# A change to a kernel

A Trainium2 kernel in raw Bass. Each change is traced through the code before it is run; then its result is given, and at the end why.

## The inputs

The reference program's inputs, by name, type and shape:

~~~text
x: float32 [64, 64, 256]
cond_256: float32 [64, 64]
L0_cond_norm_w: float32 [256, 64]
L0_cond_up_w: float32 [2048, 256]
L0_cond_down_w: float32 [256, 1024]
L1_cond_attn_gamma_w: float32 [256, 64]
L1_cond_attn_beta_w: float32 [256, 64]
L1_cond_W_q: float32 [256, 256]
L1_cond_W_k: float32 [256, 256]
L1_cond_W_v: float32 [256, 256]
L1_cond_W_o: float32 [256, 256]
L1_cond_attn_alpha_w: float32 [256, 64]
L1_cond_ffn_gamma_w: float32 [256, 64]
L1_cond_ffn_beta_w: float32 [256, 64]
L1_cond_gate_w: float32 [1024, 256]
L1_cond_hidden_w: float32 [1024, 256]
L1_cond_out_w: float32 [256, 1024]
L1_cond_out_b: float32 [256]
L1_cond_ffn_alpha_w: float32 [256, 64]
L2_cond_Wd: float32 [128, 256]
L2_cond_bd: float32 [128]
L2_cond_Wu: float32 [256, 128]
L2_cond_bu: float32 [256]
L2_cond_Wdd: float32 [32768, 64]
L2_cond_bdd: float32 [32768]
L2_cond_Wdu: float32 [32768, 64]
L2_cond_bdu: float32 [32768]
L3_cond_weight: float32 [256]
L3_cond_bias: float32 [256]
L3_cond_lin_w: float32 [256, 64]
L3_cond_lin_b: float32 [256]
~~~

## The kernel

This version passes the check below. Parts that the changes do not touch are left out, as marked.

~~~python
from contextlib import ExitStack
import numpy as np
import concourse.bass as bass
from concourse import mybir
F32 = mybir.dt.float32
F32R = mybir.dt.float32r
BF16 = mybir.dt.bfloat16
ALU = mybir.AluOpType
ACT = mybir.ActivationFunctionType
AX = mybir.AxisListType
P = 128
B, L, D = 64, 64, 256
TOKENS = B * L
HALVES = D // P
CB = 8
T = CB * L
CHUNKS = TOKENS // T
# ... lines 18 to 34 left out
def build(nc, xT, condT, condW, vecs, mask, genW, upT, downT, qkvoT, ffT, outT, out):
    ctx = ExitStack()
    with ctx:
        def sb(stack, name, shape, dt=F32):
            return stack.enter_context(nc.sbuf_tensor(name, shape, dt))
        def sem(name):
            return ctx.enter_context(nc.semaphore(name))
        bank = [ctx.enter_context(nc.psum_tensor(f"bank{i}", [P, 512], F32)) for i in range(4)]
# ... lines 43 to 54 left out
        parity = sb(ctx, "parity", [P, 2])
        raw_a = sb(ctx, "raw_a", [P, 2 * 2048])
# ... lines 57 to 70 left out
        def setup():
            w = ExitStack()
            with w:
# ... lines 74 to 89 left out
                with nc.Block() as block:
                    @block.sync
                    def _(sp):
                        for dst, src in ((cT[0:COND], condT), (cT[COND:P], condT), (cW[:], condW), (vec[:], vecs), (parity[:], mask)):
                            sp.dma_start(dst, src).then_inc(small_in, 16)
                        sp.dma_start(x[:, :, 0:T], xTh[:, :, 0:T]).then_inc(x_in[0], 16)
                        sp.dma_start(raw_a[:].rearrange("p (k n) -> p k n", k=2), upT).then_inc(raw_ready, 16)
                        for h in range(2):
                            for j in range(2):
                                sp.dma_start(cin[h * GSTAGES:(h + 1) * GSTAGES, j], genW[GK - 1 - j, :, h]).then_inc(base_in, 16)
                        sp.dma_start(x[:, :, T:2 * T], xTh[:, :, T:2 * T]).then_inc(x_in[1], 16)
                        sp.dma_start(raw_b[:].rearrange("p (k n) -> p k n", k=8), downT).then_inc(down_in, 16)
                        for c in range(2, CHUNKS):
                            sp.dma_start(x[:, :, span(c, T)], xTh[:, :, span(c, T)]).then_inc(x_in[2], 16)
                        sp.wait_ge(c_ready, 6)
# ... lines 105 to 107 left out
                        sp.wait_ge(base_sent, 32)
# ... lines 109 to 125 left out
                    def _(dve):
                        nc.vector.memset(hsd[:], 0.0).then_inc(hs_ready, 1)
                        nc.vector.memset(ones[:], 1.0).then_inc(set_dve, 1)
                        nc.vector.memset(mean1[:], 1.0 / D).then_inc(set_dve, 1)
# ... lines 130 to 134 left out
                        for h in range(2):
                            at = slice(h * COND, (h + 1) * COND)
                            nc.vector.tensor_scalar(hsd[at, at], cT[at], 0.1, None, ALU.mult).then_inc(hs_ready, 1)
# ... lines 138 to 143 left out
                        nc.vector.tensor_tensor(w2[:], vec[:, WEIGHT, :], vec[:, WEIGHT, :], ALU.mult).then_inc(cv_dve, 1)
                        for h in range(HALVES):
                            nc.vector.tensor_scalar(cv[:, SHIFT3, h], cv[:, SHIFT3, h], vec[:, BIAS, h:h + 1],
                                                    vec[:, WEIGHT, h:h + 1], ALU.add, ALU.mult).then_inc(cv_dve, 1)
# ... lines 148 to 159 left out
                        nc.vector.scalar_tensor_tensor(out=cs[:], in0=cin[:, 1], scalar=0.1, in1=cin[:, 0],
                                                       op0=ALU.mult, op1=ALU.add).then_inc(c_ready, 1)
                        for i in range(3):
                            dve.wait_ge(c_ready, 2 * i + 1)
                            nc.vector.tensor_copy(c3[:, i], cs[:]).then_inc(c_ready, 1)
                            if i < 2:
                                dve.wait_ge(c_ready, 2 * i + 2)
                                nc.vector.tensor_tensor(cs[:], cs[:], c3[:, i], ALU.subtract).then_inc(c_ready, 1)
                        norm0.dve_lo(dve, 0, 0)
                    @block.scalar
                    def _(act):
# ... lines 171 to 181 left out
                        split_weights(act, None, raw_a[:], up_hi, up_lo, by_tile, uph_ready, upl_ready)
# ... lines 183 to 200 left out
        class InverseRoot:
            def __init__(self, s, name, eps, ms, ms_ready, used, shared=None):
                self.eps, self.ms, self.ms_ready, self.used = eps, ms, ms_ready, used
                self.base = 0
                if shared is not None:
# ... lines 206 to 217 left out
            def act_read(self, act, c, first=False):
# ... lines 219 to 222 left out
                nc.scalar.activation(self.mse[:], self.ms, ACT.Identity, bias=self.eps[:, 1:2], scale=0.5).then_inc(self.y0_ready, 1)
            def act_root(self, act, c):
                at = self.base + c
                act.wait_ge(self.y0_ready, at * 3 + 1)
                nc.scalar.activation(self.y0[:], self.mse[:], ACT.Abs_reciprocal_sqrt, scale=2.0).then_inc(self.y0_ready, 1)
                act.wait_ge(self.y0_ready, at * 3 + 2)
                nc.scalar.activation(self.y15[:], self.y0[:], ACT.Copy, scale=1.5).then_inc(self.y0_ready, 1)
            def pool_newton(self, pool, c, first=False):
                at = self.base + c
                pool.wait_ge(self.y0_ready, at * 3 + 3)
                nc.gpsimd.tensor_tensor(self.nt[:], self.mse[:], self.y0[:], ALU.mult).then_inc(self.newton, 1)
                for step in (1, 2):
                    pool.wait_ge(self.newton, at * 4 + step)
                    nc.gpsimd.tensor_tensor(self.nt[:], self.nt[:], self.y0[:], ALU.mult).then_inc(self.newton, 1)
# ... lines 237 to 239 left out
                nc.gpsimd.tensor_tensor(self.rinv[:], self.y15[:], self.nt[:], ALU.subtract).then_inc(self.newton, 1)
        class Norm(InverseRoot):
            def __init__(self, s, name, gamma, beta, ms_bank, shared=None, base=0, n_base=0):
                self.gamma, self.beta = gamma, beta
                self.xr_ready = sem(name + "_xr_ready") if shared is None else shared.xr_ready
                ms_ready = sem(name + "_ms_ready") if shared is None else shared.ms_ready
                InverseRoot.__init__(self, s, name, eps6, ms_bank, ms_ready, self.xr_ready, shared)
                self.base, self.n_base = base, n_base
                if shared is not None:
                    self.sq, self.sqs, self.n, self.hi, self.lo = shared.sq, shared.sqs, shared.n, shared.hi, shared.lo
# ... lines 250 to 255 left out
                self.hi = sb(s, name + "_hi", [P, 2, HALVES, T], F32R)
                self.lo = sb(s, name + "_lo", [P, 2, HALVES, T], F32R)
# ... lines 258 to 262 left out
            def next_layer(self, gamma, beta, ms_bank):
                return Norm(ctx, "norm", gamma, beta, ms_bank, self, self.base + CHUNKS, self.normed(CHUNKS - 1))
# ... lines 265 to 280 left out
            def dve_scale(self, dve, c, first=False):
# ... lines 282 to 285 left out
                nc.vector.tensor_tensor(self.n[:], x[:, :, span(c, T)], over_second(self.rinv[:], HALVES),
                                        ALU.mult).then_inc(self.xr_ready, 1)
            def pool_gamma(self, pool, c):
                pool.wait_ge(self.xr_ready, self.base + c + 1)
                n4 = self.n[:].rearrange("p h (b t) -> p h b t", b=CB)
                nc.gpsimd.tensor_tensor(n4, n4, over_tokens(cv[:, self.gamma, :, span(c, CB)]), ALU.mult).then_inc(self.n_ready, 1)
                if self.beta is not None:
                    pool.wait_ge(self.n_ready, self.n_base + c * 2 + 1)
                    nc.gpsimd.tensor_tensor(n4, n4, over_tokens(cv[:, self.beta, :, span(c, CB)]), ALU.add).then_inc(self.n_ready, 1)
            def normed(self, c):
                return self.n_base + (c + 1) * (1 if self.beta is None else 2)
            def act_hi(self, act, c, par):
                act.wait_ge(self.n_ready, self.normed(c))
                nc.scalar.activation(self.hi[:, par], self.n[:], ACT.Copy).then_inc(self.hi_ready, 1)
            def pool_lo(self, pool, c, par):
                pool.wait_ge(self.hi_ready, self.base + c + 1)
                nc.gpsimd.tensor_tensor(self.lo[:, par], self.n[:], self.hi[:, par].bitcast(F32),
                                        ALU.subtract).then_inc(self.lo_ready, 1)
            def dve_lo(self, dve, c, par):
                dve.wait_ge(self.hi_ready, self.base + c + 1)
                nc.vector.tensor_tensor(self.lo[:, par], self.n[:], self.hi[:, par].bitcast(F32),
                                        ALU.subtract).then_inc(self.lo_ready, 1)
            def pe_ready(self, pe, c):
                pe.wait_ge(self.lo_ready, self.base + c + 1)
        def product(out_, w_hi, w_lo, hi, lo, start, stop):
            nc.tensor.matmul(out_, w_hi, hi, start=start, stop=False)
            nc.tensor.matmul(out_, w_hi, lo, start=False, stop=False)
            return nc.tensor.matmul(out_, w_lo, hi, start=False, stop=stop)
        def split_weights(act, dve, raw, hi, lo, columns, hi_sem, lo_sem, before=0):
            for i, first in enumerate(columns):
                at, to, where = slice(first, first + 512), first // 2048, slice(first % 2048, first % 2048 + 512)
                if act is not None:
                    nc.scalar.activation(hi[to][:, where], raw[:, at], ACT.Copy).then_inc(hi_sem, 1)
# ... lines 319 to 324 stand in the diff
        norm_f = norm_a.next_layer(GAMMA_F, BETA_F, bank[4])
        k0_hi = sb(ctx, "k0_hi", [P, 2048], F32R)
        k0_lo = sb(ctx, "k0_lo", [P, 2048], F32R)
        wh_ready, wl_ready = sem("a_wh"), sem("a_wl")
        layer0_weights = ExitStack()
        up_hi = (k0_hi, sb(layer0_weights, "up_hi", [P, 2048], F32R))
        up_lo = (k0_lo, sb(layer0_weights, "up_lo", [P, 2048], F32R))
        tern = sb(layer0_weights, "tern", [P, 8, D], BF16)
# ... lines 333 to 337 left out
        def layer0():
            s = ExitStack()
            with s:
# ... lines 341 to 379 left out
                def early(c, n):
                    return isinstance(c, int) and c < n
                def norm_of(c):
                    return (early_a, c - CHUNKS) if isinstance(c, int) and c >= CHUNKS else (norm0, c)
                with nc.Block() as block:
                    @block.sync
                    def _(sp):
                        sp.dma_start(raw_a[:, 0:2048].rearrange("p (k n) -> p k n", k=2), qkvoT).then_inc(raw_ready, 16)
                        gen_base = base3.rearrange("h i n -> (h i) n")
                        def load(s, par, first):
                            if not first:
                                sp.wait_ge(gen_psum, s * 2 - 2)
                            for h in range(2):
                                sp.dma_start(gin[h * COND:(h + 1) * COND, par], genW[0:COND, s, h]).then_inc(gin_ready[par], 16)
                            sp.dma_start(gb[:, par], gen_base[:, span(s, GCOLS)]).then_inc(gin_ready[par], 16)
                        def send(s, par):
                            sp.wait_ge(gen_act, s * 2 + 2)
                            sp.dma_start(scratch[:, s], gout[:, par]).then_inc(gout_sent[par], 16)
                        load(0, 0, True)
                        load(1, 1, True)
                        with sp.Fori(1, GSTAGES // 2, 1) as i:
# ... lines 401 to 405 left out
                        sp.wait_ge(raw_ready, 32)
# ... lines 407 to 419 left out
                    def _(act):
# ... lines 421 to 425 left out
                        def generated(c, m):
# ... lines 427 to 433 left out
                            nc.scalar.activation(gout[:, m // 2 % 2, m % 2 * 512:(m % 2 + 1) * 512], bank[5], ACT.Copy).then_inc(gen_act, 1)
                        def it(c, par, what):
# ... lines 436 to 442 stand in the diff
                                if m == 0 and not early(c, 2):
                                    generated(c - 1, 7)
# ... lines 445 to 449 left out
                                if m == (4 if "c" in what else 2) and "p" in what:
# ... lines 451 to 454 left out
                                    nc.scalar.activation(r_sb[:], bank[6], ACT.Copy).then_inc(rs_ready, 1)
                                    nc.scalar.activation(s_sb[:], bank[7], ACT.Copy).then_inc(rs_ready, 1)
# ... lines 457 to 459 left out
                                if m == 5 and "r" in what:
                                    if early(c, 1):
                                        act.wait_ge(x_in[2], 16 * (CHUNKS - 2))
# ... lines 463 to 470 left out
                    def _(dve):
                        def gated(c, par, m):
                            dve.wait_ge(val_ready, c * 8 + m + 1)
                            dve.wait_ge(g_ready, c * 8 + m + 1)
                            nc.vector.tensor_tensor(h[:, par, m], bank[2 * (m % 2) + 1][:], g[:, m % 2], ALU.mult).then_inc(h_ready, 1)
                        def quantize_weights(n):
                            if n == 0:
                                dve.wait_ge(wmean, 1)
                                nc.vector.tensor_scalar(wscale[:, 1:2], bank[5][:, 0:1], 1.0 / FF, 1e-5, ALU.mult, ALU.max).then_inc(wq, 1)
                                dve.wait_ge(wq, 1)
                                nc.vector.reciprocal(wscale[:, 2:3], wscale[:, 1:2]).then_inc(wq, 1)
                                nc.vector.tensor_scalar(wscale[:, 3:4], wscale[:, 1:2], 1.0 / 127.0, None, ALU.mult).then_inc(wq, 1)
                            if n == 1:
                                dve.wait_ge(wq, 3)
                                nc.vector.tensor_scalar(wround, raw_b[:], wscale[:, 2:3], ROUND, ALU.mult, ALU.add).then_inc(wq, 1)
# ... lines 486 to 497 left out
                        def token_scales(c):
# ... lines 499 to 508 left out
                            for i in range(4):
                                nc.vector.tensor_scalar(diag[:, 1, i], ident[:], tok[:, 1, i:i + 1], wscale[:, 3:4],
                                                        ALU.mult, ALU.mult).then_inc(diag_ready, 1)
                            dve.wait_ge(tok_ready, c * 3 + 3)
                            for i in range(4):
                                nc.vector.tensor_scalar(diag[:, 0, i], ident[:], tok[:, 2, i:i + 1], 127.0,
                                                        ALU.mult, ALU.mult).then_inc(diag_ready, 1)
                        def quantize(c, par, i):
                            m2 = slice(2 * i, 2 * i + 2)
# ... lines 518 to 521 left out
                            nc.vector.tensor_tensor(h[:, par, m2], h[:, par, m2], over_second(r_sb[:], 2),
                                                    ALU.mult).then_inc(hr_ready, 1)
                            dve.wait_ge(hr_ready, c * 4 + i + 1)
                            nc.vector.tensor_scalar(q[:, m2], h[:, par, m2], ROUND, -ROUND, ALU.add, ALU.add).then_inc(q_ready, 1)
                        def leave(c):
                            for t in range(HALVES):
                                dve.wait_ge(y_ready, c * 2 + t + 1)
                                nc.vector.tensor_tensor(ys[:, t], bank[6 + t], s_sb[:], ALU.mult).then_inc(ysc_ready, 1)
                                dve.wait_ge(ysc_ready, c * 2 + t + 1)
                                xs = x[:, t, span(c, T)]
                                nc.vector.tensor_tensor(xs, xs, ys[:, t], ALU.add).then_inc(y_done, 1)
                        def it(c, par, what):
# ... lines 534 to 540 stand in the diff
                                if "c" in what:
                                    if m == 0 and "y" in what:
                                        dve.wait_ge(q_ready, c * 4 - 4)
# ... lines 544 to 561 left out
                    def _(pe):
                        def hidden(c, par, m):
# ... lines 564 to 567 left out
                            for off, done, to in ((FF, gate_ready, bank[2 * (m % 2)]), (0, val_ready, bank[2 * (m % 2) + 1])):
                                at = slice(off + m * P, off + (m + 1) * P)
                                for k in range(HALVES):
                                    mm = product(to[:], up_hi[k][:, at], up_lo[k][:, at], norm0.hi[:, par, k],
                                                 norm0.lo[:, par, k], k == 0, k == 1)
                                mm.then_inc(done, 1)
                        def generate(c, m):
                            s_par, half = m // 2 % 2, slice(m % 2 * 512, (m % 2 + 1) * 512)
# ... lines 576 to 624 left out
        def attention():
            s = ExitStack()
            with s:
                early_f = norm_f.by_bank(norm_a.ms)
# ... lines 629 to 637 stand in the diff
                rsm = sb(s, "rsm", [P, 2, 32])
                pT = sb(s, "pT", [P, 2, 2, 4, P], BF16)
                o_hi = sb(s, "o_hi", [P, HALVES, T], F32R)
                o_lo = sb(s, "o_lo", [P, HALVES, T], F32R)
                yt = sb(s, "yt", [P, HALVES, T])
                obank = bank[0]
                def pbank(c, i):
                    return bank[1 + i % 3] if early(c, 1) else bank[1]
# ... lines 646 to 653 stand in the diff
                t_ready, t_hi, t_lo = sem("a_t"), sem("a_thi"), sem("a_tlo")
                o_ready, oh_ready, ol_ready = sem("a_o"), sem("a_oh"), sem("a_ol")
                y_ready, ysc_ready, y_done = sem("a_y"), sem("a_ysc"), sem("a_ydone")
# ... lines 657 to 666 left out
                def norm_of(c):
                    return (early_f, c - CHUNKS) if isinstance(c, int) and c >= CHUNKS else (norm_a, c)
                def early(c, n):
                    return isinstance(c, int) and c < n
                with nc.Block() as block:
                    @block.sync
                    def _(sp):
                        sp.dma_start(raw_a[:].rearrange("p (k n) -> p k n", k=2), ffT).then_inc(raw_ready, 16)
# ... lines 675 to 689 stand in the diff
                            nc.gpsimd.tensor_tensor(pv, pv, over_tokens(rsm[:, half]), ALU.mult).then_inc(snorm, 1)
                        def add_output(c, t):
                            pool.wait_ge(ysc_ready, c * 2 + t + 1)
                            xs = x[:, t, span(c, T)]
                            nc.gpsimd.tensor_tensor(xs, xs, yt[:, t], ALU.add).then_inc(y_done, 1)
                        def it(c, par, what):
# ... lines 696 to 706 left out
                            if "n" in what:
                                n, k = norm_of(c + 2)
                                n.pool_newton(pool, k)
                                n, k = norm_of(c + 2)
# ... lines 711 to 719 stand in the diff
                        def q_part(c, par, t):
                            act.wait_ge(proj, c * 6 + t + 1)
# ... lines 722 to 743 stand in the diff
                            act.wait_ge(ssub, c * 4 + half * 2 + j + 1)
                            at = slice(j * 1024, (j + 1) * 1024)
                            nc.scalar.activation(pr[:, half, at], pr[:, half, at], ACT.Exp).then_inc(sexp, 1)
                        def turned(c, half, i):
                            n = c * 8 + half * 4 + i
                            act.wait_ge(t_ready, n + 1)
                            if not (early(c, 1) and half * 4 + i < 2):
                                act.wait_ge(o_ready, n - 1)
                            nc.scalar.activation(pT[:, 0, i % 2].rearrange("p g n -> p (g n)"), bank[2 + i % 2][:],
                                                 ACT.Copy).then_inc(t_hi, 1)
                        def o_part(c, half):
                            act.wait_ge(o_ready, c * 8 + half * 4 + 4)
                            if not early(c, 1):
                                act.wait_ge(y_ready, c * 2)
                            nc.scalar.activation(o_hi[:, :, half * 256:(half + 1) * 256],
                                                 obank[:].rearrange("p (t n) -> p t n", t=2), ACT.Copy).then_inc(oh_ready, 1)
# ... lines 760 to 769 stand in the diff
                            if "l" in what:
                                n, k = norm_of(c + 1)
                                n.act_hi(act, k, 1 - par)
# ... lines 773 to 791 left out
                                q_part(c + 1, 1 - par, 1)
                            if "p" in what:
                                o_part(c - 1, 0)
# ... lines 795 to 819 stand in the diff
                    @block.vector
                    def _(dve):
                        def q_part(c, par, t):
                            dve.wait_ge(q_hi, c * 2 + t + 1)
# ... lines 824 to 852 stand in the diff
                                                    score[:, 2 * j:2 * j + 2].rearrange("p g (u k) -> p (g u) k", k=L), AX.X,
                                                    ALU.max).then_inc(smax, 1)
                        def shift(c, half, j):
# ... lines 856 to 858 left out
                            nc.vector.tensor_tensor(pr[:, half, j * 1024:(j + 1) * 1024].rearrange("p (u k) -> p u k", k=L),
                                                    score[:, 2 * j:2 * j + 2].rearrange("p g (u k) -> p (g u) k", k=L),
                                                    over_tokens(mxs[:, half, j * 16:(j + 1) * 16]), ALU.subtract).then_inc(ssub, 1)
                        def sums(c, half, j):
                            dve.wait_ge(sexp, c * 4 + half * 2 + j + 1)
                            nc.vector.tensor_reduce(sm[:, half, j * 16:(j + 1) * 16],
                                                    pr[:, half, j * 1024:(j + 1) * 1024].rearrange("p (u k) -> p u k", k=L), AX.X,
# ... lines 866 to 869 left out
                        def turned(c, half, i):
                            dve.wait_ge(t_hi, c * 8 + half * 4 + i + 1)
                            nc.vector.tensor_tensor(pT[:, 1, i % 2].rearrange("p g n -> p (g n)"), bank[2 + i % 2][:],
                                                    pT[:, 0, i % 2].rearrange("p g n -> p (g n)"), ALU.subtract).then_inc(t_lo, 1)
                        def o_part(c, half):
                            dve.wait_ge(oh_ready, c * 2 + half + 1)
                            at = slice(half * 256, (half + 1) * 256)
                            nc.vector.tensor_tensor(o_lo[:, :, at], obank[:].rearrange("p (t n) -> p t n", t=2),
                                                    o_hi[:, :, at].bitcast(F32), ALU.subtract).then_inc(ol_ready, 1)
                        def leave(c, t):
                            dve.wait_ge(y_ready, c * 2 + t + 1)
                            dve.wait_ge(snorm, c * 2 + 2)
                            nc.vector.tensor_tensor(yt[:, t].rearrange("p (b k) -> p b k", b=CB),
                                                    bank[1][:].rearrange("p (b k) -> p b k", b=CB),
                                                    over_tokens(cv[:, ALPHA_A, t, span(c, CB)]), ALU.mult).then_inc(ysc_ready, 1)
                        for t in range(2):
                            q_part(0, 0, t)
                        for t in range(2):
                            k_part(0, 0, t)
                        for j in range(2):
                            v_part(0, j)
                        def it(c, par, what):
# ... lines 892 to 900 left out
                            if "w" in what:
                                leave(c - 2, 1)
                            if "p" in what:
# ... lines 904 to 911 stand in the diff
                                turned(c - 1, 0, 3)
                            if "x" in what:
                                q_part(c + 1, 1 - par, 1)
                            if "c" in what:
                                maxima(c, 0, 0)
                            if "p" in what:
                                o_part(c - 1, 0)
# ... lines 919 to 929 stand in the diff
                            if "c" in what:
                                sums(c, 0, 0)
# ... lines 932 to 935 left out
                            if "x" in what:
                                v_part(c + 1, 0)
                            if "p" in what:
                                turned(c - 1, 1, 3)
                            if "x" in what:
                                v_part(c + 1, 1)
# ... lines 942 to 947 left out
                    def _(pe):
                        def project(c, par, what_, i):
                            to = pbank(c, 2 * what_ + i)
                            if what_ < 2:
                                at = slice(i * P, (i + 1) * P)
                                for k in range(HALVES):
                                    mm = product(to[:], w[0][:, k, what_, at], w[1][:, k, what_, at], norm_a.hi[:, par, k],
                                                 norm_a.lo[:, par, k], k == 0, k == 1)
                            else:
                                for j in range(2):
                                    at = slice((2 * i + j) * P, (2 * i + j + 1) * P)
                                    part = to[:, j * D:(j + 1) * D]
                                    for k in range(HALVES):
                                        mm = product(part, norm_a.hi[:, par, k, at], norm_a.lo[:, par, k, at], w[0][:, k, 2],
# ... lines 962 to 971 left out
                        def project_k(c, par, t):
                            if early(c, 1):
                                if t == 1:
                                    pe.wait_ge(q_lo, 1)
# ... lines 976 to 991 stand in the diff
                        def scores(c, par, half, i):
                            pair, t = i // 2, i % 2
                            if i == 0:
# ... lines 995 to 1001 stand in the diff
                                    b = half * 4 + pair * 2 + e
                                    for g in range(4):
                                        rows = slice(32 * g, 32 * g + 32)
                                        mm = nc.tensor.matmul(
                                            score[e * L:(e + 1) * L, g, pair * 256 + t * P:pair * 256 + (t + 1) * P],
                                            qT[rows, par, pq, t, b * L:(b + 1) * L], kB[rows, par, pk, t, b],
# ... lines 1008 to 1020 left out
                        def weigh(c, par, half, i):
                            pair, t = i // 2, i % 2
                            pe.wait_ge(t_lo, c * 8 + half * 4 + i + 1)
                            if i == 0:
# ... lines 1025 to 1038 stand in the diff
                        def output(c, t, projected):
                            if t == 0:
                                pe.wait_ge(ol_ready, c * 2 + 2)
                                if projected:
                                    pe.wait_ge(v_lo, c * 2 + 6)
                                elif early(c, CHUNKS - 1):
# ... lines 1045 to 1049 left out
                            at = slice(t * P, (t + 1) * P)
# ... lines 1051 to 1059 left out
                        def it(c, par, what):
# ... lines 1061 to 1074 left out
                            if "n" in what:
                                if "w" in what:
                                    pe.wait_ge(ysc_ready, c * 2 - 2)
                                else:
                                    pe.wait_ge(v_lo, c * 2 + 2)
# ... lines 1080 to 1125 left out
        wd = raw_a[:].rearrange("p (c h b n) -> p c h b n", c=2, h=HALVES, b=CB)
        w_ready = [sem("b_w0"), sem("b_w1")]
        def load_generated(sp, c, par):
            rows = scratch.rearrange("(h b) q n -> h b (q n)", h=2)[:, span(c, CB)]
            half = BN * D // 2
            for h in range(2):
                sp.dma_start(wd[:, par, h], rows[h, :, 0:half].rearrange("b (p n) -> p b n", n=BN)).then_inc(w_ready[par], 16)
            for h in range(2):
                sp.dma_start(wu[h * 64:(h + 1) * 64, par],
                             rows[h, :, half:2 * half].rearrange("b (p n) -> p b n", n=D)).then_inc(w_ready[par], 16)
        def feed_forward():
            s = ExitStack()
            with s:
                norm = norm_f
                ff_hi = (k0_hi, sb(s, "ff_hi", [P, 2048], F32R))
                ff_lo = (k0_lo, sb(s, "ff_lo", [P, 2048], F32R))
# ... lines 1142 to 1162 left out
                def early(c, m, n):
                    return isinstance(c, int) and c * 8 + m < n
                with nc.Block() as block:
                    @block.sync
                    def _(sp):
                        sp.wait_ge(fh_ready, 8)
                        sp.wait_ge(fl_ready, 8)
                        for c in range(2):
                            load_generated(sp, c, c)
                        for par in range(2):
                            sp.wait_ge(w_ready[par], 64)
# ... lines 1174 to 1183 left out
                    def _(act):
                        split_weights(act, None, raw_a[:], ff_hi, ff_lo, by_tile, fh_ready, fl_ready)
# ... lines 1186 to 1190 left out
                        def high(c, m):
# ... lines 1192 to 1194 left out
                            nc.scalar.activation(h_hi[:, m % 4], h[:, m % 4], ACT.Copy).then_inc(hh_ready, 1)
                        def it(c, par, what):
                            for m in range(MT):
                                if "c" in what:
                                    silu(c, m)
                                if m == 0 and early(c, 0, 1):
                                    split_weights(act, None, raw_b[:], (out_hi,), (out_lo,), (0, 512, 1024, 1536), fh_ready, fl_ready)
# ... lines 1202 to 1214 left out
                    def _(dve):
                        split_weights(None, dve, raw_a[:], ff_hi, ff_lo, by_tile, fh_ready, fl_ready)
                        def gated(c, m):
# ... lines 1218 to 1222 left out
                            nc.vector.tensor_tensor(h[:, m % 4], bank[2 * (m % 2) + 1][:], g[:, m % 2], ALU.mult).then_inc(h_ready, 1)
                        def low(c, m):
                            dve.wait_ge(hh_ready, c * 8 + m + 1)
                            nc.vector.tensor_tensor(h_lo[:, m % 4], h[:, m % 4], h_hi[:, m % 4].bitcast(F32),
                                                    ALU.subtract).then_inc(hl_ready, 1)
                        def leave(c):
                            dve.wait_ge(used, c * 8 + 8)
                            for t in range(HALVES):
                                nc.vector.scalar_tensor_tensor(
                                    out=ys[:, t].rearrange("p (b k) -> p b k", b=CB), in0=bank[6 + t].rearrange("p (b k) -> p b k", b=CB),
                                    scalar=vec[:, OUT_B, t:t + 1], in1=over_tokens(cv[:, ALPHA_F, t, span(c, CB)]),
                                    op0=ALU.add, op1=ALU.mult).then_inc(ysc_ready, 1)
# ... lines 1235 to 1296 left out
        def bottleneck():
            s = ExitStack()
            with s:
# ... lines 1300 to 1311 left out
                o_ready = sem("b_o")
# ... lines 1313 to 1323 left out
                def early(c, n):
                    return isinstance(c, int) and c < n
                with nc.Block() as block:
                    @block.sync
                    def _(sp):
                        def load(c, par):
                            sp.wait_ge(up_ready, c * 2 - 2)
                            load_generated(sp, c, par)
                        def send(c, par):
                            sp.wait_ge(o_ready, c * 2 + 2)
                            for h in range(HALVES):
                                sp.dma_start(out[h * P:(h + 1) * P, span(c, T)], o[:, par, h]).then_inc(sent[par], 16)
# ... lines 1336 to 1343 left out
                        for par in range(2):
                            sp.wait_ge(sent[par], 16 * CHUNKS)
# ... lines 1346 to 1352 left out
                    def _(act):
                        def take(c, par):
                            if not early(c, 2):
                                act.wait_ge(z_ready, c * 2 - 2)
                            nc.scalar.activation(x_now[:, par], x[:, :, span(c, T)], ACT.Copy).then_inc(xs_ready, 1)
# ... lines 1358 to 1386 left out
                    def _(dve):
                        def it(c, par, what):
                            if "p" in what:
                                dve.wait_ge(mean_ready, c)
                                if not early(c, 3):
                                    dve.wait_ge(o_ready, c * 2 - 4)
                                nc.vector.tensor_tensor(zc[:, 1 - par], z[:, 1 - par], over_second(bank[3][:], HALVES),
                                                        ALU.subtract).then_inc(zc_ready, 1)
                            if "o" in what:
                                dve.wait_ge(root.newton, c * 4 - 4)
                                dve.wait_ge(sq_ready, c - 1)
                                nc.vector.tensor_tensor(zc[:, par], zc[:, par], over_second(root.rinv[:], HALVES), ALU.mult).then_inc(zr_ready, 1)
# ... lines 1399 to 1409 left out
                            if "o" in what:
# ... lines 1411 to 1413 left out
                                for t in range(HALVES):
                                    nc.vector.scalar_tensor_tensor(
                                        out=o[:, par, t].rearrange("p (b k) -> p b k", b=CB),
                                        in0=zc[:, par, t].rearrange("p (b k) -> p b k", b=CB), scalar=w2[:, t:t + 1],
                                        in1=over_tokens(cv[:, SHIFT3, t, span(c - 2, CB)]), op0=ALU.mult, op1=ALU.add).then_inc(o_ready, 1)
# ... lines 1419 to 1500 left out
~~~

## The check

Each version is built for the chip and then run in the instruction-level simulator with its race detector on. The run must end, and the outputs must be finite and agree with the reference within bounds. A version can fail by a data race, a semaphore race, a deadlock, NaN or inf, wrong values, a read of memory that it has not written, or a refusal by the build. The simulator fills memory that was never written with NaN and refuses most reads of bytes that still belong to an earlier tile.

## Change 1, to the kernel above

~~~diff
--- before.py
+++ after.py
@@ -319,6 +319,23 @@
                 if dve is not None:
                     dve.wait_ge(hi_sem, before + i + 1)
                     nc.vector.tensor_tensor(lo[to][:, where], raw[:, at], hi[to][:, where].bitcast(F32), ALU.subtract).then_inc(lo_sem, 1)
+        def by_parity(cols):
+            return cols.rearrange("p (h d j) -> p j h d", h=2, d=16)
+        def split_qkvo(act, dve, raw, hi, lo, hi_sem, lo_sem):
+            for k in range(2):
+                qk, v, o = (slice(k * 1024 + a, k * 1024 + b) for a, b in ((0, 512), (512, 768), (768, 1024)))
+                v_raw = raw[:, v].rearrange("p (j h d) -> p j h d", h=2, d=16)
+                if act is not None:
+                    nc.scalar.activation(hi[:, qk], raw[:, qk], ACT.Copy).then_inc(hi_sem, 1)
+                    nc.scalar.activation(by_parity(hi[:, v]), v_raw, ACT.Copy).then_inc(hi_sem, 1)
+                    nc.scalar.activation(hi[:, o], raw[:, o], ACT.Copy).then_inc(hi_sem, 1)
+                if dve is not None:
+                    dve.wait_ge(hi_sem, k * 3 + 1)
+                    nc.vector.tensor_tensor(lo[:, qk], raw[:, qk], hi[:, qk].bitcast(F32), ALU.subtract).then_inc(lo_sem, 1)
+                    dve.wait_ge(hi_sem, k * 3 + 2)
+                    nc.vector.tensor_tensor(by_parity(lo[:, v]), v_raw, by_parity(hi[:, v]).bitcast(F32), ALU.subtract).then_inc(lo_sem, 1)
+                    dve.wait_ge(hi_sem, k * 3 + 3)
+                    nc.vector.tensor_tensor(lo[:, o], raw[:, o], hi[:, o].bitcast(F32), ALU.subtract).then_inc(lo_sem, 1)
         by_tile = [k * 2048 + part * FF + group * 512 for group in range(2) for part in range(2) for k in range(2)]
         norm0 = Norm(ctx, "norm", SCALE0, None, bank[4])
         norm_a = norm0.next_layer(GAMMA_A, BETA_A, bank[1][:])
@@ -436,7 +453,7 @@
                             if "c" not in what and "p" in what:
                                 act.wait_ge(val_ready, CHUNKS * 8)
                                 act.wait_ge(raw_ready, 32)
-                                split_weights(act, None, raw_a[:], (k0_hi,), (k0_lo,), (0, 512, 1024, 1536), wh_ready, wl_ready)
+                                split_qkvo(act, None, raw_a[:], k0_hi[:], k0_lo[:], wh_ready, wl_ready)
                             for m in range(MT):
                                 if "c" in what:
                                     gelu(c, m)
@@ -534,7 +551,7 @@
                             if "p" in what:
                                 token_max(c - 1, 1 - par)
                             if "c" not in what and "p" not in what:
-                                split_weights(None, dve, raw_a[:], (k0_hi,), (k0_lo,), (0, 512, 1024, 1536), wh_ready, wl_ready)
+                                split_qkvo(None, dve, raw_a[:], k0_hi[:], k0_lo[:], wh_ready, wl_ready)
                             for m in range(MT):
                                 if early(c, 1) and m >= 4:
                                     quantize_weights(m - 4)
@@ -629,9 +646,8 @@
                 w = [a[:].rearrange("p (k m n) -> p k m n", k=2, m=4) for a in (k0_hi, k0_lo)]
                 qT = sb(s, "qT", [P, 2, 2, HALVES, T], BF16)
                 kB = sb(s, "kB", [P, 2, 2, HALVES, CB, 2 * L], BF16)
-                km = sb(s, "km", [P, 2, CB, 2, L])
                 vT = sb(s, "vT", [P, 2, 4, D], BF16)
-                vB = sb(s, "vB", [P, 2, 2, CB, D], BF16)
+                vB = sb(s, "vB", [P, 2, 2, CB, 2, P], BF16)
                 pr = sb(s, "pr", [P, 2, 2048])
                 mxs = sb(s, "mxs", [P, 2, 32])
                 sm = sb(s, "sm", [P, 2, 32])
@@ -646,8 +662,8 @@
                 zero_ready = sem("a_zero")
                 proj = sem("a_proj")
                 q_hi, q_lo = sem("a_qhi"), sem("a_qlo")
-                k_mask, k_hi, k_lo = sem("a_km"), sem("a_khi"), sem("a_klo")
-                v_hi, v_lo, v_put = sem("a_vhi"), sem("a_vlo"), sem("a_vput")
+                k_hi, k_lo = sem("a_khi"), sem("a_klo")
+                v_hi, v_lo, v_put = sem("a_vhi"), sem("a_vlo"), [sem("a_vput0"), sem("a_vput1")]
                 s_ready = sem("a_s")
                 smax, ssub, sexp = sem("a_smax"), sem("a_ssub"), sem("a_sexp")
                 ssum, srec, snorm = sem("a_ssum"), sem("a_srec"), sem("a_snorm")
@@ -675,15 +691,22 @@
                         for par in range(2):
                             sp.wait_ge(gout_sent[par], 16 * (GSTAGES // 2))
                         sp.dma_start(raw_b[:].rearrange("p (k n) -> p k n", k=8), outT).then_inc(raw_ready, 16)
+                        def place_v(c, par):
+                            sp.wait_ge(v_lo, c * 2 + 2)
+                            if c >= 2:
+                                sp.wait_ge(o_ready, c * 8 - 8)
+                            for bp in range(2):
+                                for hp in range(2):
+                                    dst = vB[hp * L:(hp + 1) * L, par].rearrange("p s (a e) h n -> p s a e h n", e=2)[:, :, :, bp, hp]
+                                    src = vT[bp * L:(bp + 1) * L].rearrange("p s a (h n) -> p s a h n", h=2)[:, :, :, hp]
+                                    sp.dma_start(dst, src).then_inc(v_put[par], 16)
+                        sp.wait_ge(zero_ready, 1)
+                        for c in range(CHUNKS):
+                            place_v(c, c % 2)
                         sp.wait_ge(raw_ready, 64)
                     @block.gpsimd
                     def _(pool):
                         nc.gpsimd.memset(vB[:], 0.0).then_inc(zero_ready, 1)
-                        def k_part(c, par, t):
-                            pool.wait_ge(k_hi, c * 2 + t + 1)
-                            nc.gpsimd.tensor_tensor(kB[:, par, 1, t].rearrange("p b k -> p (b k)"),
-                                                    km[:, t].rearrange("p b h k -> p (b h k)"),
-                                                    kB[:, par, 0, t].rearrange("p b k -> p (b k)"), ALU.subtract).then_inc(k_lo, 1)
                         def normalize(c, half):
                             pool.wait_ge(srec, c * 2 + half + 1)
                             pv = pr[:, half].rearrange("p (u k) -> p u k", k=L)
@@ -711,9 +734,6 @@
                                 n.pool_gamma(pool, k)
                             if "c" in what:
                                 normalize(c, 0)
-                            if "x" in what:
-                                k_part(c + 1, 1 - par, 0)
-                                k_part(c + 1, 1 - par, 1)
                         schedule(it, pool.Fori)
                     @block.scalar
                     def _(act):
@@ -722,22 +742,16 @@
                             if not early(c, 2):
                                 act.wait_ge(s_ready, c * 2 - 2)
                             nc.scalar.activation(qT[:, par, 0, t], pbank(c, t)[:], ACT.Copy, scale=0.25).then_inc(q_hi, 1)
-                        def k_masks(c, t):
+                        def k_part(c, par, t):
                             act.wait_ge(proj, c * 6 + t + 3)
-                            if not early(c, 1):
-                                act.wait_ge(k_hi, c * 2 + t - 1)
-                                act.wait_ge(k_lo, c * 2 + t - 1)
                             for hp in range(2):
-                                nc.scalar.activation(km[:, t, :, hp, :], pbank(c, 2 + t)[:].rearrange("p (b k) -> p b k", b=CB), ACT.Copy,
-                                                     scale=parity[:, hp:hp + 1]).then_inc(k_mask, 1)
-                        def k_part(c, par, t):
-                            act.wait_ge(k_mask, c * 4 + t * 2 + 2)
-                            nc.scalar.activation(kB[:, par, 0, t].rearrange("p b k -> p (b k)"),
-                                                 km[:, t].rearrange("p b h k -> p (b h k)"), ACT.Copy).then_inc(k_hi, 1)
-                        def v_part(c, j):
+                                nc.scalar.activation(kB[:, par, 0, t, :, hp * L:(hp + 1) * L],
+                                                     pbank(c, 2 + t)[:].rearrange("p (b k) -> p b k", b=CB), ACT.Copy,
+                                                     scale=parity[:, hp:hp + 1]).then_inc(k_hi, 1)
+                        def v_part(c, par, j):
                             act.wait_ge(proj, c * 6 + 5 + j)
                             if not early(c, 1):
-                                act.wait_ge(v_put, c * 8)
+                                act.wait_ge(v_put[1 - par], c * 32 + par * 32)
                             nc.scalar.activation(vT[:, 0, 2 * j:2 * j + 2].rearrange("p a n -> p (a n)"), pbank(c, 4 + j)[:],
                                                  ACT.Copy).then_inc(v_hi, 1)
                         def exps(c, half, j):
@@ -760,10 +774,9 @@
                         for t in range(2):
                             q_part(0, 0, t)
                         for t in range(2):
-                            k_masks(0, t)
                             k_part(0, 0, t)
                         for j in range(2):
-                            v_part(0, j)
+                            v_part(0, 0, j)
                         def it(c, par, what):
                             if "p" in what:
                                 turned(c - 1, 0, 0)
@@ -795,25 +808,23 @@
                             if "p" in what:
                                 turned(c - 1, 1, 0)
                             if "x" in what:
-                                k_masks(c + 1, 0)
+                                k_part(c + 1, 1 - par, 0)
                             if "p" in what:
                                 turned(c - 1, 1, 1)
                             if "c" in what:
                                 exps(c, 0, 0)
                             if "x" in what:
-                                k_masks(c + 1, 1)
+                                k_part(c + 1, 1 - par, 1)
                             if "p" in what:
                                 turned(c - 1, 1, 2)
                             if "c" in what:
                                 exps(c, 0, 1)
                             if "x" in what:
-                                k_part(c + 1, 1 - par, 0)
-                                v_part(c + 1, 0)
-                                k_part(c + 1, 1 - par, 1)
+                                v_part(c + 1, 1 - par, 0)
                             if "p" in what:
                                 turned(c - 1, 1, 3)
                             if "x" in what:
-                                v_part(c + 1, 1)
+                                v_part(c + 1, 1 - par, 1)
                             if "p" in what:
                                 o_part(c - 1, 1)
                         schedule(it, act.Fori)
@@ -824,29 +835,18 @@
                             nc.vector.scalar_tensor_tensor(out=qT[:, par, 1, t], in0=pbank(c, t)[:], scalar=0.25, in1=qT[:, par, 0, t],
                                                            op0=ALU.mult, op1=ALU.subtract).then_inc(q_lo, 1)
                         def k_part(c, par, t):
-                            dve.wait_ge(k_hi, c * 2 + t + 1)
-                            nc.vector.tensor_tensor(kB[:, par, 1, t].rearrange("p b k -> p (b k)"),
-                                                    km[:, t].rearrange("p b h k -> p (b h k)"),
-                                                    kB[:, par, 0, t].rearrange("p b k -> p (b k)"), ALU.subtract).then_inc(k_lo, 1)
+                            for hp in range(2):
+                                dve.wait_ge(k_hi, c * 4 + t * 2 + hp + 1)
+                                at = slice(hp * L, (hp + 1) * L)
+                                nc.vector.scalar_tensor_tensor(out=kB[:, par, 1, t, :, at],
+                                                               in0=pbank(c, 2 + t)[:].rearrange("p (b k) -> p b k", b=CB),
+                                                               scalar=parity[:, hp:hp + 1], in1=kB[:, par, 0, t, :, at],
+                                                               op0=ALU.mult, op1=ALU.subtract).then_inc(k_lo, 1)
                         def v_part(c, j):
                             dve.wait_ge(v_hi, c * 2 + j + 1)
                             at = slice(2 * j, 2 * j + 2)
                             nc.vector.tensor_tensor(vT[:, 1, at].rearrange("p a n -> p (a n)"), pbank(c, 4 + j)[:],
                                                     vT[:, 0, at].rearrange("p a n -> p (a n)"), ALU.subtract).then_inc(v_lo, 1)
-                        def v_place(c, par):
-                            dve.wait_ge(v_lo, c * 2 + 2)
-                            if early(c, 1):
-                                dve.wait_ge(zero_ready, 1)
-                            if not early(c, 2):
-                                dve.wait_ge(o_ready, c * 8 - 8)
-                            for part in range(2):
-                                for bp in range(2):
-                                    for hp in range(2):
-                                        dst = vB[hp * L:(hp + 1) * L, par, part].rearrange(
-                                            "p (a e) (j h d) -> p a e j h d", e=2, h=2, d=16)[:, :, bp, :, hp, :]
-                                        src = vT[bp * L:(bp + 1) * L, part].rearrange(
-                                            "p a (j h d) -> p a j h d", h=2, d=16)[:, :, :, hp, :]
-                                        nc.vector.tensor_copy(dst, src).then_inc(v_put, 1)
                         def maxima(c, half, j):
                             dve.wait_ge(s_ready, c * 2 + half + 1)
                             nc.vector.tensor_reduce(mxs[:, half, j * 16:(j + 1) * 16],
@@ -904,8 +904,6 @@
                                 sums(c - 1, 1, 0)
                                 turned(c - 1, 0, 2)
                                 sums(c - 1, 1, 1)
-                            if "c" in what:
-                                v_place(c, par)
                             if "x" in what:
                                 q_part(c + 1, 1 - par, 0)
                             if "p" in what:
@@ -919,11 +917,16 @@
                                 turned(c - 1, 1, 0)
                             if "c" in what:
                                 maxima(c, 0, 1)
+                            if "x" in what:
+                                k_part(c + 1, 1 - par, 0)
+                            if "c" in what:
                                 shift(c, 0, 0)
                             if "p" in what:
                                 turned(c - 1, 1, 1)
                             if "c" in what:
                                 shift(c, 0, 1)
+                            if "x" in what:
+                                k_part(c + 1, 1 - par, 1)
                             if "n" in what:
                                 n, k = norm_of(c + 2)
                                 n.dve_scale(dve, k)
@@ -976,16 +979,16 @@
                             elif t == 0:
                                 pe.wait_ge(q_lo, c * 2 + 2)
                             else:
-                                pe.wait_ge(k_mask, c * 4 + 2)
+                                pe.wait_ge(k_lo, c * 4 + 2)
                             project(c, par, 1, t)
                         def project_v(c, par, j):
                             if early(c, 1):
                                 if j == 0:
                                     pe.wait_ge(q_lo, 2)
                                 else:
-                                    pe.wait_ge(k_mask, 2)
+                                    pe.wait_ge(k_lo, 2)
                             elif j == 0:
-                                pe.wait_ge(k_mask, c * 4 + 4)
+                                pe.wait_ge(k_lo, c * 4 + 4)
                             else:
                                 pe.wait_ge(v_lo, c * 2 + 1)
                             project(c, par, 2, j)
@@ -995,7 +998,7 @@
                                 if not (early(c, 1) and half == 0):
                                     pe.wait_ge(ssub, c * 4 + half * 2)
                                 if half == 0:
-                                    pe.wait_ge(k_lo, c * 2 + 2)
+                                    pe.wait_ge(k_lo, c * 4 + 4)
                                     pe.wait_ge(q_lo, c * 2 + 2)
                             for n, (pq, pk) in enumerate(((0, 0), (0, 1), (1, 0))):
                                 for e in range(2):
@@ -1025,14 +1028,14 @@
                                 if not (early(c, 1) and half == 0):
                                     pe.wait_ge(ol_ready, c * 2 + half)
                                 if half == 0:
-                                    pe.wait_ge(v_put, c * 8 + 8)
+                                    pe.wait_ge(v_put[par], c * 32 - par * 32 + 64)
                             for e in range(2):
                                 b = half * 4 + pair * 2 + e
                                 for n, (pv, pp) in enumerate(((0, 0), (0, 1), (1, 0))):
                                     for g in range(4):
                                         at = t * 256 + (pair * 2 + e) * L
                                         mm = nc.tensor.matmul(obank[32 * g:32 * g + 32, at:at + L],
-                                                              vB[:, par, pv, b, t * P + 32 * g:t * P + 32 * g + 32],
+                                                              vB[:, par, pv, b].rearrange("p h (d j) -> p (h d) j", j=8)[:, :, t * 4 + g],
                                                               pT[:, pp, i % 2, g, e * L:(e + 1) * L], start=(n == 0), stop=(n == 2),
                                                               tile_position=(0, 32 * g))
                             mm.then_inc(o_ready, 1)
~~~

### Trace

1. The hunks, in order.
   - `split_qkvo` and `by_parity`: a new split of raw_a into k0_hi and k0_lo, permuting the v columns, with six increments each of `wh_ready` and `wl_ready` instead of four. Both layer0 calls change.
   - `km` goes; `vB` becomes `[P,2,2,CB,2,P]`. `k_mask` goes; `v_put` becomes two semaphores.
   - Sync gains `place_v`. Pool loses `k_part`.
   - ACT `k_part` writes kB hi from PSUM through parity. ACT `v_part` waits on `v_put[1 - par]`.
   - DVE `k_part` uses `scalar_tensor_tensor` on PSUM. `v_place` goes, and `k_part` enters the loop.
   - PE waits on `k_mask` become `k_lo`, scores use `c*4+4`, and weigh reads a step-8 weight slice.

2. Weight columns. For k=0: qk is 0:512, v is 512:768, o is 768:1024. For k=1 each adds 1024. This matches `w` as (k m n), with v at m=2. Raw v column j*32+h*16+d goes to h*128+d*8+j. Source and destination are both [128,8,2,16], and 256 columns are all written. Three free dims are already used by `pool_gamma`. DVE waits 1,2,3 and 4,5,6 follow ACT's order of qk, v, o. The hi and lo views use one permutation.

3. Does a reader of the weights stop at the old count of four? The readers printed are in attention's later Block. Any other wait on `wl_ready` lies in omitted lines, so none is assumed. The old `val_ready, CHUNKS * 8` wait still stands before the overwrite of k0.

4. `place_v` shapes. The destination is 64 partitions, s=2, a=4, n=128; the source is the same. Destination steps are 2048 and 512, source steps 1024 and 256, each collapsing to 8 rows of 128. Partition remains dim 0, with different start partitions on the two sides where hp and bp differ. Each run is 256 contiguous bytes. Block a holds batches 2a+bp, and the destination picks e=bp. Partition half hp receives only h=hp, and the other half stays at zero from the memset. `sp.wait_ge(zero_ready, 1)` precedes every placement.

5. Weigh reads `"p h (d j) -> p (h d) j"`. The h step 128 equals 16*8, so the group is one dim of 32 with step 8. For t=1, g=2, j is 6, which formerly was columns 192:224 in order h*16+d. The new rows have the same order. The result is the same product.

6. `v_put` counts: four DMAs of 16 give 64 per chunk.
   - Weigh c=0: 64. c=1: 32-32+64=64. c=2: 128. c=7: 224-32+64=256.
   - ACT `v_part` c=1, par=1: `v_put[0]`>=64. c=2: `v_put[1]`>=64. c=7: `v_put[0]`>=256, which is chunks 0,2,4,6.
   All equal full totals of issued groups.

7. Could chunk c+2's completions satisfy chunk c's wait early? `place_v(c+2)` waits for `v_lo` of c+2. That follows ACT's `v_part(c+1)`, which waited for all of chunk c's group. It also waits `o_ready` 8c+8, so PE has finished chunk c. The groups on one semaphore do not overlap. The Trainium skill's DMA page warns that two in-flight DMAs sharing a semaphore can fill each other's count, and only full totals of issued groups are used.

8. vT and vB reuse. ACT overwrites vT hi after the previous placement has landed; DVE overwrites lo after `v_hi`. vB[par] is overwritten after `o_ready >= c*8-8`, which is 8 for c=2 and so covers chunk 0. The `o_ready` wait lost from DVE is not needed for pT: `t_hi` comes from ACT, which waited `o_ready` n-1.

9. kB reuse. ACT's `q_part` for the same chunk already waited `s_ready, c * 2 - 2`, so chunk c-2's scores are finished before `k_part` writes. Those scores had waited for both lo parts. DVE writes lo only after the matching `k_hi`. Counts: four per chunk, with c=0, t=1, hp=1 waiting 4 and c=7 waiting 32. Scores wait c*4+4. Both halves of every kB row are written.

10. PSUM reuse for k. Looped projections share bank[1]. Project k1 waits `k_lo` c*4+2, so DVE's second half of t=0 is done and through `k_hi` both ACT reads are too. v0 waits c*4+4. In chunk 0, k0 is bank 3, k1 bank 1, v0 bank 2, v1 bank 3; v1 waits `k_lo` 2. No PE write meets a reader.

11. What of ACT and DVE on one bank? ACT issues hp=0 with `k_hi` 1, then hp=1. DVE starts after `k_hi` 1, so DVE's hp=0 read of bank 3 and ACT's hp=1 read of it are unordered and probably overlap. The Trainium skill's PSUM page says even two reads by these engines can collide on the chip. No bytes are written by either, so an ordinary race detector has no conflicting pair; whether the check's bank rule counts two reads is not shown. The DVE output hp=0 and ACT output hp=1 occupy disjoint kB columns. This stays an open risk.

12. Deadlock in the loop. ACT: turned(1,0), k0, turned(1,1), exps(0,0), k1, turned(1,2), exps(0,1). DVE: turned(1,0), maxima(0,1), k0, shift(0,0), turned(1,1), shift(0,1), k1. Each DVE k wait has its ACT source earlier; exps(0,0) needs shift(0,0), which of ACT's k0 and k1 needs only k0. PE's k1 now also needs maxima(c,0,1), hence scores half 0; PE's order is omitted. Sync's placement of c needs only work of iteration c-1, and v(c+1) follows it.

13. Operands. DVE k has one PSUM tensor, one SBUF tensor and an fp32 [P,1] scalar, writing bf16 to SBUF: legal. parity was loaded in setup. Masked value minus masked hi is exactly the residue formerly computed through km. SBUF shrinks by km.

14. Weighing. Layout, counts and reuse all close. The riskiest new access is the paired ACT and DVE read of a k bank. PE's overwrite of that bank is closed by `pe.wait_ge(k_lo, c * 4 + 2)` and its sibling, but nothing orders the two reads. With neither access a write, the forecast is a pass, and a bank conflict is the main alternative.

Verdict before the run: it passes the check (chance of passing: 62 in 100).

### Result

The version failed with a data race.

~~~text
PsumBankConflict: PSUM bank conflict (core 0): DVE READ(bank3) and the earlier Activation READ(bank3) both use PSUM bank 3, partitions 0-31, and nothing orders them: the earlier instruction is Activation instruction #215 and engine DVE is only synchronized with Activation instructions through #214.
Prior Instruction I-3131 : ACT Activation out=[dt.bfloat16@kB_set+64:[[8192, 128], [128, 8], [1, 64]]] in=[dt.float32@bank3_set:[[512, 128], [1, 512]], 0, dt.float32@parity_set+1:[[2, 128], [1, 1]], 0] func=ActivationFunctionType.Copy  update:S[a_khi]++1
Current Instruction I-3689 : DVE TensorScalarPtr wait:S[a_khi]>=1 out=[dt.bfloat16@kB_set+2048:[[8192, 128], [128, 8], [1, 64]]] in=[dt.float32@bank3_set:[[512, 128], [1, 512]], dt.float32@parity_set:[[2, 128], [1, 1]], dt.bfloat16@kB_set:[[8192, 128], [128, 8], [1, 64]]] op0=AluOpType.mult reverse0=False op1=AluOpType.subtract reverse1=False apply_transpose=False is_tensor_scalar_addr=False is_scalar_tensor_tensor=True is_tensor_tensor_scan=False negate_second_output=False  update:S[a_klo]++1
~~~

## Trying a fix

Step 11 already found this fault. Its unordered pair on bank 3 is Activation instruction #215, the hp=1 read with `parity_set+1`, against the DVE hp=0 read. The DVE wait `S[a_khi]>=1` reaches only #214. DVE must wait for both ACT reads.

~~~diff
--- before.py
+++ after.py
@@ -836,6 +836,6 @@
                                                            op0=ALU.mult, op1=ALU.subtract).then_inc(q_lo, 1)
                         def k_part(c, par, t):
+                            dve.wait_ge(k_hi, c * 4 + t * 2 + 2)
                             for hp in range(2):
-                                dve.wait_ge(k_hi, c * 4 + t * 2 + hp + 1)
                                 at = slice(hp * L, (hp + 1) * L)
                                 nc.vector.scalar_tensor_tensor(out=kB[:, par, 1, t, :, at],
~~~

The wait becomes 2 and 4 in chunk 0, so both ACT reads of a k bank finish before DVE touches it; PE still waits for both DVE reads before reusing it. ACT issues its two halves together, so no wait cycle is added. The remaining risks are PE's left-out order around `project_k`, the strided placement DMAs and any left-out weight count, none of which the stopped run has confirmed. A pass is likelier than not. Chance of passing: 77 in 100.

The patched version passed the check.

The run confirms that one wait for both ACT halves removes the bank conflict and that the kernel, with its new placement and counts, passes the simulator's check; the patched version was not run on a chip. It cures the fault and gives up only the overlap of DVE's hp=0 half with ACT's hp=1 half. The printed `q_part` and `v_part` have one ACT read per wait, so they need no such mending.

## Why change 1 failed

The Trainium skill's PSUM page gives the deciding rule: two engines may not use one bank and 32-partition quadrant at once, reads against reads included. Before the change only ACT's `k_masks` read the k bank. The lo parts were computed from `km` in SBUF, so DVE had no bank access to order.

On a chip the page reports error 1004 and mostly wrong data for colliding ScalarE and VectorE reads; the early wait permits such an overlap.

The trace in hindsight. Step 11 found the unordered reads, then left them as "an open risk" because "No bytes are written by either". Step 14 turned that into a pass. Both left room for a check that does not count two reads, although the PSUM page cited in step 11 says that they can collide. The check as printed does not mention bank conflicts; the result shows that it counts them. The `k_hi` wait with `hp + 1` beside two ACT reads of one `pbank(c, 2 + t)`, read with that page's rule, was enough to forecast a bank conflict.

Step 10's narrower claim, that no PE write meets a reader, is not contradicted. For the banks that hold k it rests on `k_lo` counts, and the patched version keeps them.

Step 9's "DVE writes lo only after the matching `k_hi`" holds for the kB data, yet the same count does not protect the bank.

To carry over. When one engine reads a PSUM bank several times with an increment each, check that a second engine's reads of the same bank and quadrant are ordered against each of them, here by a wait for the last, and not only against the one that produced its SBUF operand. Two reads by ScalarE and VectorE conflict when they share a bank and a 32-partition quadrant and nothing orders them.
